# A change to a kernel

A Trainium2 kernel in raw Bass. Each change is traced through the code before it is run; then its result is given, and at the end why.

## The inputs

The reference program's inputs, by name, type and shape:

~~~text
L0_attn_hidden_states: float32 [4, 1024, 256]
L0_attn_Wq: float32 [256, 256]
L0_attn_Wk: float32 [256, 128]
L0_attn_Wv: float32 [256, 128]
L0_attn_Wo: float32 [256, 256]
L0_ffn_w1: float32 [1024, 256]
L0_ffn_b1: float32 [1024]
L0_ffn_w2: float32 [256, 1024]
L0_ffn_b2: float32 [256]
~~~

## The kernel

This version passes the check below. Parts that the changes do not touch are left out, as marked.

~~~python
from contextlib import ExitStack
import concourse.bass as bass
from concourse import mybir
F32 = mybir.dt.float32
F32R = mybir.dt.float32r
BF16 = mybir.dt.bfloat16
I32 = mybir.dt.int32
ALU = mybir.AluOpType
ACT = mybir.ActivationFunctionType
AX_X = mybir.AxisListType.X
RMAX = bass.bass_isa.ReduceOp.max
P = 128
WIN = 128
# ... lines 14 to 20 stand in the diff
TC = CH // P
def kernel_program(nc, x, Wq, Wk, Wv, Wo, w1, b1, w2, b2, out):
    B, S, D = x.shape
    F = w1.shape[0]
    T = S // P
    NC = S // CH
    KD = D // P
    FT = F // P
    H, HD = 16, D // 16
    KVH = Wk.shape[1] // HD
    REP = H // KVH
    QT = H * HD // P
    HT = P // HD
    NQ = 4
# ... lines 35 to 37 left out
    KROWS = NPART * HD
    SHIFT_ROWS = 3
    KEEPN = max(1, int(KEEP * S))
    VW = HD + 1
    assert (KD, QT, NC, T, KVH * HD) == (2, 2, 2, 8, P)
    STEPS = [(c, g, kb) for c in range(NC) for g in range(H // NQ) for kb in range(TC * (c + 1))]
    NSTEP = len(STEPS)
    NG = NC * H // NQ
    GROUP_END = [max(i for i, (c, g, _) in enumerate(STEPS) if c * (H // NQ) + g == n) for n in range(NG)]
    C1 = GROUP_END[H // NQ - 1] + 1
# ... lines 48 to 51 left out
        c, _, kb = STEPS[i]
        return TC * c <= kb + 1 < TC * (c + 1)
    def spans(i):
        c, _, kb = STEPS[i]
        lo = P * max(0, kb - TC * c)
        return lo, min(CH, max(lo, P * (kb + 2 - TC * c)))
    with ExitStack() as ctx:
        def sb(name, shape, dt=F32):
            return ctx.enter_context(nc.sbuf_tensor(name, shape, dt))
        def sem(name):
            s = ctx.enter_context(nc.semaphore(name))
            sems.append(s)
            return s
        sems = []
        ident = sb("ident", [P, P])
        ones = sb("ones", [P, P])
        before = sb("before", [P, P], BF16)
        after = sb("after", [P, P], BF16)
# ... lines 70 to 77 left out
        b2_bc = sb("b2_bc", [P, D])
# ... lines 79 to 81 left out
        shift = sb("shift", [P, 1])
        exact_flag = sb("exact_flag", [P, 1], I32)
        xn = sb("xn", [P, T, D])
        xT_hi = sb("xT_hi", [P, KD, S], F32R)
        xT_lo = sb("xT_lo", [P, KD, S], F32R)
# ... lines 87 to 92 left out
        near_mask = sb("near_mask", [P, T, P], BF16)
        mask_ident = sb("mask_ident", [P, P], BF16)
        key_bias = sb("key_bias", [P, T])
        landmark = sb("landmark", [P, T])
# ... lines 97 to 104 stand in the diff
        attT = sb("attT", [P, QT, CH])
        den = sb("den", [P, P])
        rden = den
        rden_bc = sb("rden_bc", [P, QT, CH])
        resid = sb("resid", [P, CH])
        stats = sb("stats", [P, T, 6])
        mv = sb("mv", [P, T, 2])
        root_in = sb("root_in", [P, T + 1])
        root = sb("root", [P, T + 1])
        root_t = sb("root_t", [P, T + 1])
# ... lines 115 to 133 stand in the diff
        w_nat = scratch[:, 0:KD * NW].rearrange("p (k n) -> p k n", k=KD)
        wk_rep = scratch[:, KD * NW:KD * NW + KD * D].rearrange("p (k n) -> p k n", k=KD)
        gram = scratch[:, KD * (NW + D):KD * (NW + D) + D]
        sc_ps = ctx.enter_context(nc.psum_tensor("sc_ps", [P, 4, CH], F32))
        att_ps = ctx.enter_context(nc.psum_tensor("att_ps", [P, 2, CH], F32))
        aux_ps = ctx.enter_context(nc.psum_tensor("aux_ps", [P, 2, CH], F32))
        dve_chain, act_chain, pool_chain = sem("dve_chain"), sem("act_chain"), sem("pool_chain")
        w1_in, w2_in, wqkv_in, wo_in, b_in, x_in = (sem(n) for n in ("w1_in", "w2_in", "wqkv_in", "wo_in", "b_in", "x_in"))
        consts_done, wabs_done, wtotal_done, tern_done, wT_done = (
            sem(n) for n in ("consts_done", "wabs_done", "wtotal_done", "tern_done", "wT_done"))
        wnat_split, gram_done, gram_sum_done, bound_sum_done, bound_ps_done, bound_max_done, bound_root_done = (
            sem(n) for n in ("wnat_split", "gram_done", "gram_sum_done", "bound_sum_done", "bound_ps_done",
                             "bound_max_done", "bound_root_done"))
        aux_done = sem("aux_done")
# ... lines 148 to 163 stand in the diff
            def f(ins):
                counter[0] += 1
                ins.then_inc(chain, 1)
                eng.wait_ge(chain, counter[0])
            return f
        def clear_semaphores():
            with nc.Block(no_gpsimd_drain=True) as block:
                @block.sync
                def _(sp):
                    lo = min(s.num for s in sems)
                    assert [s.num for s in sems] == list(range(lo, lo + len(sems)))
                    sp.sem_clear(range(lo, lo + len(sems)))
        with nc.Block(no_gpsimd_drain=True) as block:
            @block.sync
            def _(sp):
                sp.dma_start(w1_nat, w1.rearrange("(t p) d -> p t d", p=P)).then_inc(w1_in, 16)
                sp.dma_start(w2_nat, w2.rearrange("(t p) f -> p t f", p=P)).then_inc(w2_in, 16)
                sp.dma_start(b1_sb[:, :], b1.rearrange("(t p) -> p t", p=P), allow_slow_non_contiguous=True).then_inc(b_in, 16)
                sp.dma_start(b2_bc[0:1, :], b2.rearrange("(a n) -> a n", a=1)).then_inc(b_in, 16)
                sp.wait_ge(b_in, 32)
                sp.wait_ge(x_in, 16)
            @block.scalar
            def _(act):
                act.dma_start(w_nat[:, :, 0:D], Wq.rearrange("(k p) n -> p k n", p=P)).then_inc(wqkv_in, 16)
                act.dma_start(w_nat[:, :, D:D + P], Wk.rearrange("(k p) n -> p k n", p=P)).then_inc(wqkv_in, 16)
# ... lines 189 to 310 left out
        def row_maxima():
# ... lines 312 to 343 left out
            with nc.Fori(0, T) as t:
                with nc.Block(no_gpsimd_drain=True) as block:
# ... lines 346 to 357 left out
                    def _(dve):
# ... lines 359 to 363 left out
                        for h in range(H):
                            dve.wait_ge(sc_done, h + 1)
                            ps = sc_ps[:, 2 * (h % 2):2 * (h % 2) + 2, :].rearrange("p a n -> p (a n)")
                            dve.tensor_tensor(masked, ps, mask, ALU.add).then_inc(masked_done, 1)
                            dve.wait_ge(masked_done, h + 1)
                            lk(dve.tensor_reduce(row_max[:, h:h + 1], masked, AX_X, ALU.max))
                        dve.tensor_scalar(row_max, row_max, -1.0, None, ALU.mult).then_inc(max_done, 1)
# ... lines 371 to 374 left out
                        dve.tensor_tensor(parts[:, 2, :], left, parts[:, 1, :], ALU.subtract).then_inc(max_split, 1)
                    @block.scalar
                    def _(act):
                        act.wait_ge(max_row_done, 1)
                        act.activation(parts[:, 0, :], aux_ps[0:H, 0, 0:P], ACT.Copy).then_inc(aux_first, 1)
                    @block.sync
                    def _(sp):
                        sp.wait_ge(max_split, 1)
                        for r in range(SHIFT_ROWS):
                            sp.dma_start(q_stack[KROWS + r:KROWS + r + 1, :, bass.ds(t * P, P)],
# ... lines 385 to 415 stand in the diff
                return [(n,) + j[1:] for n, j in enumerate(jobs) if lo <= j[0] < hi]
            bank_of, used = [], [0, 0]
            for j in jobs:
                if j[1] == "ffn_down" and j[3]:
                    bank_of.append(bank_of[-1])
                    continue
                bank = sum(used) % 2
# ... lines 423 to 425 left out
            with nc.Block(no_gpsimd_drain=True) as block:
                @block.sync
                def _(sp):
                    def stack_q(c):
                        cs = slice(c * CH, (c + 1) * CH)
                        for i in range(NPART):
                            for m in range(QT):
                                sp.dma_start(q_stack[i * HD:(i + 1) * HD, m * HT:(m + 1) * HT, cs],
                                             q_parts[:, m, QPART[i], cs]).then_inc(stack_in[c], 16)
# ... lines 435 to 456 stand in the diff
                                sp.dma_start(rden_bc[:, m, s * P:(s + 1) * P],
                                             src.unsqueeze(1).to_broadcast([HT, HD, P])).then_inc(rden_in, 16)
# ... lines 459 to 486 stand in the diff
                        stack_q(0)
                    if prep:
                        sp.wait_ge(stack_in[0], 16 * NPART * QT)
                        sp.wait_ge(kstack_in, 16 * NPART)
                @block.tensor
                def _(pe):
                    def job(n, kind, *a):
                        bank, before_it = bank_of[n]
                        ps = aux_ps[:, bank, :]
                        if before_it and not (kind == "ffn_down" and a[1]):
                            pe.wait_ge(aux_free[bank], before_it)
                        if kind == "ffn_up":
                            c, f, _ = a
                            for k in range(KD):
                                for part in (xT_hi, xT_lo):
                                    last = pe.matmul(ps, w1T[:, k, f * P:(f + 1) * P], part[:, k, c * CH:(c + 1) * CH],
                                                     start=(k == 0 and part is xT_hi), stop=(k == KD - 1 and part is xT_lo))
# ... lines 504 to 518 stand in the diff
                                                 start=(k == 0), stop=(k == KD - 1))
                        elif kind == "transpose":
                            k, c = a
                            pe.wait_ge(xn_done, TC * (c + 1))
                            for q in range(TC):
                                last = pe.transpose(ps[:, q * P:(q + 1) * P], xn[:, c * TC + q, k * P:(k + 1) * P], ident[:, :])
                        elif kind in ("k_proj", "q_proj"):
                            m, c = a if kind == "q_proj" else (QT, a[0])
                            pe.wait_ge(xT_done, KD * NC)
                            ws, xs = slice(m * P, (m + 1) * P), slice(c * CH, (c + 1) * CH)
                            mms = [(w, xp, k) for k in range(KD) for w, xp in ((wqkv_hi, xT_hi), (wqkv_hi, xT_lo), (wqkv_lo, xT_hi))]
                            for i, (w, xp, k) in enumerate(mms):
                                last = pe.matmul(ps, w[:, k, ws], xp[:, k, xs], start=(i == 0), stop=(i == len(mms) - 1))
                        elif kind == "v_proj":
                            for q in range(TC):
                                t = a[0] * TC + q
                                mms = [(xp, w, k) for k in range(KD) for xp, w in ((xT_hi, wqkv_hi), (xT_lo, wqkv_hi), (xT_hi, wqkv_lo))]
# ... lines 536 to 551 stand in the diff
                                t = a[0] * TC + q
                                last = pe.transpose(ps[:, q * P:(q + 1) * P], score[:, t:t + 1].to_broadcast([P, P]), ident[:, :])
                        elif kind == "dilate":
                            pe.wait_ge(lm_done, 1)
                            for i in range(3):
                                last = pe.matmul(ps[:, 0:T], band[:, i, :], lm_pad[:, i:i + T], start=(i == 0), stop=(i == 2))
                        last.then_inc(aux_done, 1)
                    def scores(i, u):
# ... lines 560 to 567 stand in the diff
                                pe.wait_ge(exp_done, 2 * (i - 1) + u + 1)
                            for hh in range(2):
                                h = g * NQ + 2 * u + hh
                                last = pe.matmul(sc_ps[:, 2 * u + hh, lo:CH], k_stack[0:KROWS + SHIFT_ROWS, h // REP, kb * P:(kb + 1) * P],
                                                 q_stack[0:KROWS + SHIFT_ROWS, h, c * CH + lo:(c + 1) * CH], start=True, stop=(near == lo))
                            if near > lo:
                                first = 0 if has_tri(i) else kb + 1
                                end = kb + 2 if has_local(i) else 1
                                for hh in range(2):
                                    last = pe.matmul(sc_ps[:, 2 * u + hh, lo:near], mask_ident[:, :], near_mask[:, first:end:kb + 1, :],
                                                     start=False, stop=True)
                            last.then_inc(sc_done, 1)
                    def values(i):
# ... lines 581 to 590 left out
                        last.then_inc(pv_done, 1)
# ... lines 592 to 611 left out
                def _(act):
                    def job(n, kind, *a):
                        bank, before_it = bank_of[n]
                        ps = aux_ps[:, bank, :]
                        if kind == "ffn_up":
# ... lines 617 to 623 stand in the diff
                            act.wait_ge(aux_done, n + 1)
                            act.activation(xT_hi[:, k, c * CH:(c + 1) * CH], ps, ACT.Copy).then_inc(aux_first, 1)
                        elif kind in ("k_proj", "q_proj"):
                            dst = k_parts[:, 0, a[0] * CH:(a[0] + 1) * CH] if kind == "k_proj" else \
                                q_parts[:, a[0], 0, a[1] * CH:(a[1] + 1) * CH]
                            act.wait_ge(aux_done, n + 1)
                            if main and kind == "q_proj":
                                act.wait_ge(stack_in[1], 16 * NPART * QT)
                            act.activation(dst, ps, ACT.Copy).then_inc(aux_first, 1)
                        elif kind == "v_proj":
                            act.wait_ge(aux_done, n + 1)
                            for q in range(TC):
                                t = a[0] * TC + q
                                last = act.activation(v_sb[:, t, 0:KVH * VW].rearrange("p (j w) -> p j w", w=VW)[:, :, 0:HD],
                                                      ps[:, q * P:(q + 1) * P].rearrange("p (j d) -> p j d", d=HD), ACT.Copy)
                            last.then_inc(aux_free[bank], 1)
                        elif kind == "score_row":
                            act.wait_ge(aux_done, n + 1)
# ... lines 642 to 656 stand in the diff
                            act.wait_ge(sc_done, 2 * i + u + 1)
                            us = slice(2 * u, 2 * u + 2)
                            if near > lo:
                                last = act.activation(probs[:, i % 3, us, lo:near], sc_ps[:, us, lo:near], ACT.Exp,
                                                      bias=shift[:, 0:1], scale=HD ** -0.5)
                            if near < CH:
                                last = act.activation(probs[:, i % 3, us, near:CH], sc_ps[:, us, near:CH], ACT.Exp,
                                                      bias=key_bias[:, kb:kb + 1], scale=HD ** -0.5)
                            last.then_inc(exp_done, 1)
# ... lines 666 to 671 stand in the diff
                            exps(i)
# ... lines 673 to 694 stand in the diff
                    def rsqrt(m):
                        v, y, t = root_in[:, 0:m], root[:, 0:m], root_t[:, 0:m]
                        lk(dve.tensor_scalar(y.bitcast(I32), v.bitcast(I32), -0.5, 1597463007.0, ALU.mult, ALU.add))
                        lk(dve.tensor_scalar(v, v, -0.5, None, ALU.mult))
                        for _ in range(3):
                            lk(dve.tensor_tensor(t, v, y, ALU.mult))
                            lk(dve.tensor_tensor(t, t, y, ALU.mult))
# ... lines 702 to 734 stand in the diff
                            m = c * KD + k
# ... lines 736 to 749 stand in the diff
                            part = [(k_parts[:, r, c * CH:(c + 1) * CH] if kind == "k_proj" else
                                     q_parts[:, a[0], r, c * CH:(c + 1) * CH]) for r in range(3)]
                            dve.wait_ge(aux_first, first + 1)
                            ins = dve.tensor_tensor(resid[:, :], ps, part[0], ALU.subtract)
                            ins.then_inc(aux_free[bank], 1)
                            dve.wait_ge(aux_free[bank], before_it + 1)
                            lk(dve.tensor_copy(part[1], resid[:, :]))
                            ins = dve.tensor_tensor(part[2], resid[:, :], part[1], ALU.subtract)
                            if kind == "q_proj":
                                ins.then_inc(q_split, 1)
# ... lines 760 to 780 stand in the diff
                                dve.wait_ge(x_in, 16)
                            lk(dve.bn_stats(stats[:, k, :], xn[:, k, :]))
                            lk(dve.bn_aggr(mv[:, k, :], stats[:, k, :]))
                        elif k == T:
                            lk(dve.tensor_scalar(root_in[:, 0:T], mv[:, :, 1], LN_EPS, None, ALU.add))
                            rsqrt(T)
                            lk(dve.tensor_copy(rstd[:, :], root[:, 0:T]))
                    def normalise_x(t):
                        dve.tensor_scalar(xn[:, t, :], xn[:, t, :], mv[:, t, 0:1], rstd[:, t:t + 1], ALU.subtract, ALU.mult).then_inc(xn_done, 1)
# ... lines 790 to 803 stand in the diff
                    def rank(t):
                        if t == 0:
                            dve.wait_ge(score_done, 1)
# ... lines 807 to 820 stand in the diff
                            dve.tensor_scalar(lm_pad[:, 1:T + 1], score_t[:, :], float(KEEPN), None, ALU.is_lt).then_inc(lm_done, 1)
                    def group_out(n):
                        dve.wait_ge(pv_done, GROUP_END[n] + 1)
# ... lines 824 to 837 stand in the diff
                        for k in range(T):
                            normalise_x(k)
                    for j in jobs_at(-9, 0):
                        job(*j)
                    for i in range(last_step + 1 if not main else NSTEP + LAG):
                        for j in jobs_at(i - 0.5, i):
                            job(*j)
                        for j in jobs_at(i, i + 0.5):
                            job(*j)
                        if main:
# ... lines 848 to 884 stand in the diff
    import numpy as _np
    import concourse.bacc as _bacc
    from concourse import mybir as _mybir
    from concourse.bass_utils import run_bass_kernel_spmd as _run
# ... lines 889 to 899 left out
~~~

## The check

Each version is built for the chip and then run in the instruction-level simulator with its race detector on. The run must end, and the outputs must be finite and agree with the reference within bounds. A version can fail by a data race, a semaphore race, a deadlock, NaN or inf, wrong values, a read of memory that it has not written, or a refusal by the build. The simulator fills memory that was never written with NaN and refuses most reads of bytes that still belong to an earlier tile. The race detector takes semaphore waits and drains, with what follows from them, as order. Queue order serves between TensorE's matmuls and transposes, except in the row-tile case below; on another engine it does not order a compute instruction's write after an earlier compute instruction's read, whatever the distance. It also counts as data races, when nothing orders them, two engines on one PSUM bank and 32-partition quadrant, reads included; two matmuls from different row tiles of one tiling mode into one bank and quadrant; and two Pool instructions in which different Q7 cores both read or both write the same 16 partitions, the cores being counted from each operand's start partition. A wait on an engine's compute instruction covers its earlier compute instructions. Most reads of SBUF or PSUM bytes last written under another tensor's name are refused, padding included.

## Change 1, to the kernel above

~~~diff
--- before.py
+++ after.py
@@ -14,7 +14,6 @@
 KEEP, ALPHA, HOPS = 0.33, 0.7, 2
 NEG = 10000.0
 LN_EPS, DIV_EPS = 1e-5, 1e-6
-EXP_MAX = 88.0
 MASK_UNIT = 200.0
 BOUND_MAX = 32.0
 CH = 512
@@ -97,8 +96,6 @@
         hid = sb("hid", [P, 2, CH])
         h_hi = sb("h_hi", [P, FT, CH], F32R)
         h_lo = sb("h_lo", [P, FT, CH], F32R)
-        zbuf = sb("zbuf", [P, D])
-        ebuf = sb("ebuf", [P, D])
         gate = sb("gate", [P, TC, D])
         prod = sb("prod", [P, D])
         att_raw = sb("att_raw", [P, CH])
@@ -115,19 +112,17 @@
         rstd = sb("rstd", [P, T])
         ssq = sb("ssq", [P, T + 1])
         norm = sb("norm", [P, T + 1])
-        colsum = sb("colsum", [P, KD, NC])
-        mean = sb("mean", [P, KD])
-        mean_sq = sb("mean_sq", [P, KD])
-        mean_hl = sb("mean_hl", [P, KD, 2], F32R)
-        dots = sb("dots", [P, 2 * T + 2])
+        dots = sb("dots", [P, T])
         score = sb("score", [P, T])
         score_t = sb("score_t", [P, T])
         count = sb("count", [P, T, 4])
         lm_pad = sb("lm_pad", [P, T + 2], BF16)
         score_row = rden_bc[:, :, :].rearrange("p a n -> p (a n)")
         junk = resid[:, :].bitcast(BF16)
+        mean_row = prod
         w1_nat = probs[:, 0].rearrange("p a n -> p (a n)").rearrange("p (t d) -> p t d", d=D)
         w2_nat = probs[:, 1].rearrange("p a n -> p (a n)").rearrange("p (t f) -> p t f", f=F)
+        x_prev = hid[:, :, :].rearrange("p a n -> p (a n)").rearrange("p (t d) -> p t d", d=D)
         head_block = hid[:, 0, 0:P]
         w_tmp = probs[:, 2].rearrange("p a n -> p (a n)")
         scratch = q_parts[:, :, :, :].rearrange("p a b n -> p (a b n)").bitcast(F32)
@@ -148,16 +143,16 @@
         aux_free = [sem("aux_free0"), sem("aux_free1")]
         aux_first = sem("aux_first")
         var_done, std_root, xn_done, xT_done = (sem(n) for n in ("var_done", "std_root", "xn_done", "xT_done"))
-        mean_done, norm_in, norm_root, score_done, row_done, lm_done = (
-            sem(n) for n in ("mean_done", "norm_in", "norm_root", "score_done", "row_done", "lm_done"))
+        dots_done, score_done, row_done, lm_done = (
+            sem(n) for n in ("dots_done", "score_done", "row_done", "lm_done"))
         stack_in = [sem("stack_in0"), sem("stack_in1")]
         kstack_in, q_split = sem("kstack_in"), sem("q_split")
-        commit_done, mask_done = sem("commit_done"), sem("mask_done")
         sc_done, exp_done, pv_done = (sem(n) for n in ("sc_done", "exp_done", "pv_done"))
         att_out, att_in, rden_done, rden_in, attT_done = (
             sem(n) for n in ("att_out", "att_in", "rden_done", "rden_in", "attT_done"))
-        hid_split, z_done, ez_done, prod_done, y_done, xres_in, y_out = (
-            sem(n) for n in ("hid_split", "z_done", "ez_done", "prod_done", "y_done", "xres_in", "y_out"))
+        hid_split, hi_done, hid_split_pool, z_done, gate_done, prod_done, y_done, xres_in, y_out = (
+            sem(n) for n in ("hid_split", "hi_done", "hid_split_pool", "z_done", "gate_done", "prod_done", "y_done", "xres_in", "y_out"))
+        xprev_in = sem("xprev_in")
         masked_done, max_done, max_row_done, max_split, max_in = (
             sem(n) for n in ("masked_done", "max_done", "max_row_done", "max_split", "max_in"))
         def link(eng, chain, counter):
@@ -385,31 +380,38 @@
                                          parts[:, r, :]).then_inc(max_in, 16)
                         sp.wait_ge(max_in, 16 * SHIFT_ROWS)
                 clear_semaphores()
-        def jobs_of(main, prep):
+        def jobs_of(main, prep, prev):
             jobs = []
+            n_prev = TC if prev else 0
+            if prev:
+                jobs += [(4 + t // 2, "out_proj", TC + t, t) for t in range(TC)]
             if main:
-                jobs += [(1 + 2 * (2 * t + half), "ffn_down", t, half) for t in range(TC) for half in range(2)]
+                jobs += [(at, "ffn_down", i // 2, i % 2) for i, at in enumerate(FFN_DOWN_AT)]
                 jobs += [(C1 - 0.5, "ffn_up", 1, f, f) for f in range(FT)]
-                jobs += [(C1 + at, "out_proj", t) for t, at in enumerate((11, 13, 15, 16))]
+                jobs += [(C1 + at, "out_proj", t, n_prev + t) for t, at in enumerate((11, 13, 15, 16))]
                 jobs += [(C1 + 18 + 2 * t + half, "ffn_down", TC + t, half) for t in range(TC) for half in range(2)]
-                jobs += [(NSTEP + 5, "out_proj", TC + t) for t in range(TC)]
+            if main and not prep:
+                jobs += [(NSTEP + 5, "out_proj", TC + t, n_prev + TC + t) for t in range(TC)]
             if prep:
                 s = C1 if main else 0
                 jobs += [(s + 1 + KD * c + k, "transpose", k, c) for c in range(NC) for k in range(KD)]
                 jobs += [(s + 5 + c, "k_proj", c) for c in range(NC)]
-                jobs += [(s + 7, "mean_dot")]
+                jobs += [(s + 5, "mean_row")]
                 jobs += [(s + at, "q_proj", m, c) for (m, c), at in zip(((0, 0), (1, 0), (0, 1), (1, 1)), (8, 10, 12, 14))]
                 jobs += [(s + 17, "score_row", i) for i in range(2)]
                 jobs += [(s + 28, "dilate")]
                 jobs += [(NSTEP + 3, "v_proj", i) for i in range(2)]
                 jobs += [(NSTEP + 4, "ffn_up", 0, f, f + (FT if main else 0)) for f in range(FT)]
             return sorted(jobs, key=lambda j: j[0])
+        FFN_DOWN_AT = (6, 7, 9, 10, 11, 12, 13, 14)
         RANK_AT = 19
-        def turn(b, main, prep, x_next):
+        LN_AT = 5
+        def turn(b, main, prep, prev, x_next):
             if main:
                 with nc.If(exact != 0):
                     row_maxima()
-            jobs = jobs_of(main, prep)
+            jobs = jobs_of(main, prep, prev)
+            n_prev = TC if prev else 0
             S0 = C1 if main else 0
             last_step = NSTEP + 5
             def jobs_at(lo, hi):
@@ -435,22 +437,18 @@
                     def stack_k():
                         for i in range(NPART):
                             sp.dma_start(k_stack[i * HD:(i + 1) * HD, :, :], k_parts[:, KPART[i], :]).then_inc(kstack_in, 16)
-                    if main:
-                        stack_q(1)
-                    if prep and main:
-                        sp.dma_start(xn[:, :, :], x_next.rearrange("(t p) d -> p t d", p=P)).then_inc(x_in, 16)
                     def att_group(n):
                         c, g = n // (H // NQ), n % (H // NQ)
                         sp.wait_ge(att_out, n + 1)
-                        if c == 1 and g == 0:
-                            sp.wait_ge(aux_done, 1 + max(i for i, j in enumerate(jobs) if j[1] == "out_proj" and j[2] < TC))
+                        if g == 0 and (c == 1 or prev):
+                            sp.wait_ge(aux_done, 1 + [i for i, j in enumerate(jobs) if j[1] == "out_proj"][n_prev - 1 + c * TC])
                         h = g * NQ
                         for q in range(NQ):
                             row = (h % HT + q) * HD
                             sp.dma_start(attT[row:row + HD, h // HT, :], att_raw[32 * q:32 * q + HD, :]).then_inc(att_in, 16)
                         sp.dma_start(den[h * TC:(h + NQ) * TC, :], att_raw[HD:P:32, :]).then_inc(att_in, 16)
-                    def spread_rden(c):
-                        sp.wait_ge(rden_done, c + 1)
+                    def spread_rden(turn_no):
+                        sp.wait_ge(rden_done, turn_no + 1)
                         for m in range(QT):
                             for s in range(TC):
                                 src = rden[m * HT * TC + s:(m + 1) * HT * TC:TC, :]
@@ -459,28 +457,44 @@
                     if main:
                         xb = x[b].rearrange("(t p) d -> p t d", p=P)
                         ob = out[b].rearrange("(t p) d -> p t d", p=P)
+                        if prev:
+                            xp = x[b - 1].rearrange("(t p) d -> p t d", p=P)
+                            op = out[b - 1].rearrange("(t p) d -> p t d", p=P)
+                            spread_rden(0)
+                            sp.dma_start(x_prev, xp[:, TC:T, :]).then_inc(xprev_in, 16)
+                        if prep:
+                            sp.dma_start(xn[:, :, :], x_next.rearrange("(t p) d -> p t d", p=P)).then_inc(x_in, 16)
+                        stack_q(1)
+                        if prev:
+                            sp.wait_ge(y_done, TC)
+                            sp.dma_start(op[:, TC:T, :], x_prev).then_inc(y_out, 16)
                         for n in range(4):
                             att_group(n)
-                        spread_rden(0)
+                        spread_rden(int(prev))
+                        x_end = TC if prep else T
                         if prep:
                             sp.wait_ge(aux_done, n_transposes[-1] + 1)
-                        sp.dma_start(xn[:, :, :], xb).then_inc(xres_in, 16)
+                            sp.wait_ge(dots_done, T)
+                        sp.dma_start(xn[:, 0:x_end, :], xb[:, 0:x_end, :]).then_inc(xres_in, 16)
                         att_group(4)
                         if prep:
                             sp.wait_ge(q_split, 2)
                             stack_q(0)
                         att_group(5)
-                        sp.wait_ge(y_done, TC)
+                        sp.wait_ge(y_done, n_prev + TC)
                         sp.dma_start(ob[:, 0:TC, :], xn[:, 0:TC, :]).then_inc(y_out, 16)
                         att_group(6)
                         if prep:
                             sp.wait_ge(sc_done, 2 * NSTEP)
                             stack_k()
                         att_group(7)
-                        spread_rden(1)
-                        sp.wait_ge(y_done, 2 * TC)
-                        sp.dma_start(ob[:, TC:T, :], xn[:, TC:T, :]).then_inc(y_out, 16)
-                        sp.wait_ge(y_out, 32)
+                        if prep:
+                            sp.wait_ge(att_in, 16 * (NQ + 1) * NG)
+                        else:
+                            spread_rden(prev + 1)
+                            sp.wait_ge(y_done, n_prev + 2 * TC)
+                            sp.dma_start(ob[:, TC:T, :], xn[:, TC:T, :]).then_inc(y_out, 16)
+                        sp.wait_ge(y_out, 16 * (prev + 1 + (not prep)))
                     else:
                         sp.wait_ge(q_split, QT * NC)
                         stack_k()
@@ -504,15 +518,16 @@
                         elif kind == "ffn_down":
                             t, half = a
                             if t >= TC:
-                                pe.wait_ge(hid_split, FT)
+                                pe.wait_ge(hid_split, FT // 2)
+                                pe.wait_ge(hid_split_pool, FT // 2)
                             q = t % TC
                             for f in range(half * FT // 2, (half + 1) * FT // 2):
                                 for part in (h_hi, h_lo):
                                     last = pe.matmul(ps[:, 0:D], part[:, f, q * P:(q + 1) * P], w2T[:, f, :],
                                                      start=(f == 0 and part is h_hi), stop=(f == FT - 1 and part is h_lo))
                         elif kind == "out_proj":
-                            t, = a
-                            pe.wait_ge(attT_done, t // TC + 1)
+                            t, u = a
+                            pe.wait_ge(attT_done, u // TC + 1)
                             q = t % TC
                             for k in range(KD):
                                 last = pe.matmul(ps[:, 0:D], attT[:, k, q * P:(q + 1) * P], wo_sb[:, k, :],
@@ -536,16 +551,9 @@
                                 for i, (xp, w, k) in enumerate(mms):
                                     last = pe.matmul(ps[:, q * P:(q + 1) * P], xp[:, k, t * P:(t + 1) * P], w[:, k, D + P:NW],
                                                      start=(i == 0), stop=(i == len(mms) - 1))
-                        elif kind == "mean_dot":
-                            pe.wait_ge(mean_done, 1)
+                        elif kind == "mean_row":
                             for t in range(T):
-                                for k in range(KD):
-                                    for part in (xT_hi, xT_lo):
-                                        pe.matmul(ps[:, 2 * t:2 * t + 2], part[:, k, t * P:(t + 1) * P], mean_hl[:, k, :],
-                                                  start=(k == 0 and part is xT_hi), stop=(k == KD - 1 and part is xT_lo))
-                            for k in range(KD):
-                                last = pe.matmul(ps[:, 2 * T:2 * T + 1], ones[:, :], mean_sq[:, k:k + 1],
-                                                 start=(k == 0), stop=(k == KD - 1))
+                                last = pe.matmul(ps[:, 0:D], ones[:, :], xn[:, t, :], start=(t == 0), stop=(t == T - 1))
                         elif kind == "score_row":
                             pe.wait_ge(score_done, 1)
                             for q in range(TC):
@@ -560,8 +568,6 @@
                         c, g, kb = STEPS[i]
                         if i == C1 and u == 0:
                             pe.wait_ge(stack_in[1], 16 * NPART * QT)
-                        if i == 0 and u == 0:
-                            pe.wait_ge(mask_done, 1)
                         lo, near = spans(i)
                         if True:
                             if i >= 1:
@@ -617,7 +623,9 @@
                             c, f, u = a
                             act.wait_ge(aux_done, n + 1)
                             if u >= 2:
-                                act.wait_ge(hid_split, u - 1)
+                                act.wait_ge([hid_split, hid_split_pool][u % 2], u // 2)
+                            if u == 0 and prev:
+                                act.wait_ge(y_out, 16)
                             act.activation(hid[:, u % 2, :], ps, ACT.Gelu, bias=b1_sb[:, f:f + 1]).then_inc(aux_free[bank], 1)
                         elif kind == "transpose":
                             k, c = a
@@ -642,15 +650,12 @@
                             act.activation(score_row[:, a[0] * CH:(a[0] + 1) * CH], ps, ACT.Copy).then_inc(row_done, 1)
                             act.wait_ge(row_done, a[0] + 1)
                             act.sem_inc(aux_free[bank], 1)
-                        elif kind == "ffn_down" and a[1]:
-                            t = a[0]
-                            act.wait_ge(z_done, t + 1)
-                            act.activation(ebuf[:, :], ebuf[:, :], ACT.Exp, scale=-1.0).then_inc(ez_done, 1)
+                    def gates(c):
+                        act.wait_ge(z_done, TC * (c + 1))
+                        act.activation(gate[:, :, :], gate[:, :, :], ACT.Silu).then_inc(gate_done, 1)
                     def exps(i):
                         c, g, kb = STEPS[i]
                         lo, near = spans(i)
-                        if i == 0:
-                            act.wait_ge(commit_done, 1)
                         if i >= 3:
                             act.wait_ge(pv_done, i - 2)
                         for u in range(2):
@@ -666,6 +671,8 @@
                     for j in jobs_at(-9, 0):
                         job(*j)
                     for i in range(NSTEP if main else last_step + 1):
+                        if main and i == C1:
+                            gates(0)
                         for j in jobs_at(i - 0.5, i):
                             job(*j)
                         if main:
@@ -673,22 +680,28 @@
                         for j in jobs_at(i, i + 0.5):
                             job(*j)
                     if main:
+                        gates(1)
                         for j in jobs_at(NSTEP - 0.5, 999):
                             job(*j)
                 @block.gpsimd
                 def _(pool):
-                    def residual(t):
-                        if t == 0:
+                    def residual(t, u):
+                        if u == 0 and prev:
+                            pool.wait_ge(xprev_in, 16)
+                        if u == n_prev:
                             pool.wait_ge(xres_in, 16)
-                        pool.wait_ge(prod_done, t + 1)
-                        pool.tensor_tensor(xn[:, t, :], xn[:, t, :], prod[:, :], ALU.add).then_inc(y_done, 1)
-                    if main:
-                        for i in range(NSTEP):
-                            for _, kind, *a in jobs_at(i - 0.5, i + 0.5):
-                                if kind == "out_proj":
-                                    residual(a[0])
-                        for t in range(TC, T):
-                            residual(t)
+                        pool.wait_ge(prod_done, u + 1)
+                        x_tile = x_prev[:, t - TC, :] if u < n_prev else xn[:, t, :]
+                        pool.tensor_tensor(x_tile, x_tile, prod[:, :], ALU.add).then_inc(y_done, 1)
+                    def split_rest(f, u):
+                        pool.wait_ge(hi_done, u // 2 + 1)
+                        pool.tensor_tensor(h_lo[:, f, :], hid[:, u % 2, :], h_hi[:, f, :].bitcast(F32),
+                                           ALU.subtract).then_inc(hid_split_pool, 1)
+                    for _, kind, *a in jobs_at(-9, 999):
+                        if kind == "out_proj":
+                            residual(*a)
+                        if kind == "ffn_up" and a[2] % 2:
+                            split_rest(*a[1:])
                 @block.vector
                 def _(dve):
                     lk = link(dve, dve_chain, [0])
@@ -702,33 +715,39 @@
                             lk(dve.scalar_tensor_tensor(y, t, 1.5, y, ALU.add, ALU.mult))
                     def commit():
                         lk(dve.tensor_scalar(key_bias[:, :], landmark[:, :], -1.0, NEG, ALU.add, ALU.mult))
-                        dve.tensor_scalar(key_bias[:, :], key_bias[:, :], shift[:, 0:1], None, ALU.add).then_inc(commit_done, 1)
+                        lk(dve.tensor_scalar(key_bias[:, :], key_bias[:, :], shift[:, 0:1], None, ALU.add))
                         lk(dve.tensor_scalar(near_mask[:, 0, :], before[:, :], MASK_UNIT, None, ALU.mult))
                         for t in range(T - 1):
                             last = dve.tensor_scalar(near_mask[:, t + 1, :], before[:, :], landmark[:, t:t + 1], -MASK_UNIT, ALU.max, ALU.mult)
                         lk(last)
-                        dve.tensor_scalar(near_mask[:, 1:T, :], near_mask[:, 1:T, :], MASK_UNIT, None, ALU.add).then_inc(mask_done, 1)
+                        dve.tensor_scalar(near_mask[:, 1:T, :], near_mask[:, 1:T, :], MASK_UNIT, None, ALU.add)
                     def job(n, kind, *a):
                         bank, before_it = bank_of[n]
                         ps = aux_ps[:, bank, :]
                         if kind == "ffn_up":
                             c, f, u = a
                             dve.wait_ge(aux_free[bank], before_it + 1)
-                            lk(dve.tensor_copy(h_hi[:, f, :], hid[:, u % 2, :]))
-                            dve.tensor_tensor(h_lo[:, f, :], hid[:, u % 2, :], h_hi[:, f, :].bitcast(F32), ALU.subtract).then_inc(hid_split, 1)
+                            ins = dve.tensor_copy(h_hi[:, f, :], hid[:, u % 2, :])
+                            if u % 2:
+                                ins.then_inc(hi_done, 1)
+                            else:
+                                lk(ins)
+                                dve.tensor_tensor(h_lo[:, f, :], hid[:, u % 2, :], h_hi[:, f, :].bitcast(F32), ALU.subtract).then_inc(hid_split, 1)
                         elif kind == "ffn_down" and a[1]:
                             t = a[0]
                             dve.wait_ge(aux_done, n + 1)
-                            lk(dve.tensor_tensor(zbuf[:, :], ps[:, 0:D], b2_bc[:, :], ALU.add))
+                            dve.tensor_tensor(gate[:, t % TC, :], ps[:, 0:D], b2_bc[:, :], ALU.add).then_inc(z_done, 1)
+                            dve.wait_ge(z_done, t + 1)
                             dve.sem_inc(aux_free[bank], 1)
-                            dve.tensor_scalar(ebuf[:, :], zbuf[:, :], -EXP_MAX, None, ALU.max).then_inc(z_done, 1)
                         elif kind == "out_proj":
-                            t, = a
+                            t, u = a
                             dve.wait_ge(aux_done, n + 1)
-                            if t >= 1:
-                                dve.wait_ge(y_done, t)
+                            if u >= 1:
+                                dve.wait_ge(y_done, u)
+                            if u >= n_prev and t % TC == 0:
+                                dve.wait_ge(gate_done, t // TC + 1)
                             dve.tensor_tensor(prod[:, :], ps[:, 0:D], gate[:, t % TC, :], ALU.mult).then_inc(prod_done, 1)
-                            dve.wait_ge(prod_done, t + 1)
+                            dve.wait_ge(prod_done, u + 1)
                             dve.sem_inc(aux_free[bank], 1)
                         elif kind == "transpose":
                             k, c = a
@@ -736,14 +755,8 @@
                             dve.wait_ge(aux_first, m + 1)
                             dve.tensor_tensor(xT_lo[:, k, c * CH:(c + 1) * CH], ps,
                                               xT_hi[:, k, c * CH:(c + 1) * CH].bitcast(F32), ALU.subtract).then_inc(xT_done, 1)
-                            dve.tensor_reduce(colsum[:, k, c:c + 1], ps, AX_X, ALU.add).then_inc(aux_free[bank], 1)
-                            if m == KD * NC - 1:
-                                dve.wait_ge(aux_free[bank], before_it + 1)
-                                lk(dve.tensor_tensor(mean[:, :], colsum[:, :, 0], colsum[:, :, 1], ALU.add))
-                                lk(dve.tensor_scalar(mean[:, :], mean[:, :], 1.0 / S, None, ALU.mult))
-                                lk(dve.tensor_copy(mean_hl[:, :, 0], mean[:, :]))
-                                lk(dve.tensor_tensor(mean_hl[:, :, 1], mean[:, :], mean_hl[:, :, 0].bitcast(F32), ALU.subtract))
-                                dve.tensor_tensor(mean_sq[:, :], mean[:, :], mean[:, :], ALU.mult).then_inc(mean_done, 1)
+                            dve.wait_ge(xT_done, m + 1)
+                            dve.sem_inc(aux_free[bank], 1)
                         elif kind in ("k_proj", "q_proj"):
                             first = KD * NC + (a[0] if kind == "k_proj" else NC + a[1] * QT + a[0])
                             c = a[0] if kind == "k_proj" else a[1]
@@ -760,21 +773,15 @@
                                 dve.wait_ge(q_split, 1 + QT * c + a[0])
                             else:
                                 lk(ins)
-                        elif kind == "mean_dot":
+                        elif kind == "mean_row":
                             dve.wait_ge(aux_done, n + 1)
-                            dve.tensor_copy(dots[:, 0:2 * T + 1], ps[:, 0:2 * T + 1]).then_inc(aux_free[bank], 1)
+                            if n_prev:
+                                dve.wait_ge(y_done, n_prev)
+                            dve.tensor_scalar(mean_row[:, :], ps[:, 0:D], 1.0 / S, None, ALU.mult).then_inc(aux_free[bank], 1)
                             dve.wait_ge(aux_free[bank], before_it + 1)
-                            dve.tensor_copy(norm[:, 0:T], ssq[:, 0:T])
-                            lk(dve.tensor_copy(norm[:, T:T + 1], dots[:, 2 * T:2 * T + 1]))
                         elif kind == "dilate":
                             dve.wait_ge(aux_done, n + 1)
                             dve.tensor_scalar(landmark[:, :], ps[:, 0:T], 1.0, None, ALU.min).then_inc(aux_free[bank], 1)
-                    def silu(t):
-                        dve.wait_ge(ez_done, t + 1)
-                        e = ebuf[:, :]
-                        lk(dve.tensor_scalar(e, e, 1.0, None, ALU.add))
-                        lk(dve.reciprocal(e, e))
-                        lk(dve.tensor_tensor(gate[:, t % TC, :], zbuf[:, :], e, ALU.mult))
                     def layer_norm(k):
                         if k < T:
                             if k == 0 and main:
@@ -790,14 +797,20 @@
                         dve.wait_ge(xn_done, t + 1)
                         lk(dve.scalar_tensor_tensor(resid[:, 0:D], xn[:, t, :], 1.0, xn[:, t, :], ALU.mult, ALU.mult,
                                                     accum_out=ssq[:, t:t + 1]))
+                    def token_dot(t):
+                        ins = dve.scalar_tensor_tensor(resid[:, 0:D], xn[:, t, :], 1.0, mean_row[:, :], ALU.mult, ALU.mult,
+                                                       accum_out=dots[:, t:t + 1])
+                        ins.then_inc(dots_done, 1)
+                        dve.wait_ge(dots_done, t + 1)
                     def token_scores():
-                        lk(dve.tensor_copy(root_in[:, :], norm[:, :]))
+                        lk(dve.scalar_tensor_tensor(resid[:, 0:D], mean_row[:, :], 1.0, mean_row[:, :], ALU.mult, ALU.mult,
+                                                    accum_out=ssq[:, T:T + 1]))
+                        lk(dve.tensor_copy(root_in[:, :], ssq[:, :]))
                         rsqrt(T + 1)
-                        lk(dve.tensor_tensor(norm[:, :], norm[:, :], root[:, :], ALU.mult))
-                        lk(dve.tensor_tensor(score_t[:, :], dots[:, 0:2 * T:2], dots[:, 1:2 * T:2], ALU.add))
+                        lk(dve.tensor_tensor(norm[:, :], ssq[:, :], root[:, :], ALU.mult))
                         lk(dve.tensor_scalar(root_t[:, 0:T], norm[:, 0:T], norm[:, T:T + 1], DIV_EPS, ALU.mult, ALU.add))
                         lk(dve.reciprocal(root_t[:, 0:T], root_t[:, 0:T]))
-                        lk(dve.tensor_tensor(score_t[:, :], score_t[:, :], root_t[:, 0:T], ALU.mult))
+                        lk(dve.tensor_tensor(score_t[:, :], dots[:, :], root_t[:, 0:T], ALU.mult))
                         lk(dve.tensor_scalar(score_t[:, :], score_t[:, :], -(1.0 - ALPHA), None, ALU.mult))
                         lk(dve.tensor_scalar(score[:, :], norm[:, 0:T], ALPHA, None, ALU.mult))
                         dve.tensor_tensor(score[:, :], score[:, :], score_t[:, :], ALU.add).then_inc(score_done, 1)
@@ -807,14 +820,14 @@
                             dve.wait_ge(row_done, 2)
                         own, at = score[:, t:t + 1], slice(t * P, (t + 1) * P)
                         if t > 0:
-                            lk(dve.tensor_scalar(junk[:, 0:t * P], score_row[:, 0:t * P], own, 0.0, ALU.is_ge, ALU.add,
-                                                 accum_out=count[:, t, 0:1]))
+                            dve.tensor_scalar(junk[:, 0:t * P], score_row[:, 0:t * P], own, 0.0, ALU.is_ge, ALU.add,
+                                              accum_out=count[:, t, 0:1])
                         if t < T - 1:
-                            lk(dve.tensor_scalar(junk[:, 0:S - (t + 1) * P], score_row[:, (t + 1) * P:S], own, 0.0, ALU.is_gt, ALU.add,
-                                                 accum_out=count[:, t, 1:2]))
-                        lk(dve.scalar_tensor_tensor(junk[:, 0:P], score_row[:, at], own, before[:, :], ALU.is_ge, ALU.mult,
+                            dve.tensor_scalar(junk[:, (t + 1) * P:S], score_row[:, (t + 1) * P:S], own, 0.0, ALU.is_gt, ALU.add,
+                                              accum_out=count[:, t, 1:2])
+                        lk(dve.scalar_tensor_tensor(junk[:, at], score_row[:, at], own, before[:, :], ALU.is_ge, ALU.mult,
                                                     accum_out=count[:, t, 2:3]))
-                        lk(dve.scalar_tensor_tensor(junk[:, 0:P], score_row[:, at], own, after[:, :], ALU.is_gt, ALU.mult,
+                        lk(dve.scalar_tensor_tensor(junk[:, at], score_row[:, at], own, after[:, :], ALU.is_gt, ALU.mult,
                                                     accum_out=count[:, t, 3:4]))
                         if t == T - 1:
                             lk(dve.tensor_reduce(score_t[:, :], count[:, :, :], AX_X, ALU.add))
@@ -824,14 +837,15 @@
                         if n >= 1:
                             dve.wait_ge(att_in, 16 * (NQ + 1) * n)
                         dve.tensor_copy(att_raw[:, :], att_ps[:, n % 2, :]).then_inc(att_out, 1)
-                    def reciprocals(c):
-                        dve.wait_ge(att_in, 16 * (NQ + 1) * (H // NQ) * (c + 1))
+                    def reciprocals(groups):
+                        if groups:
+                            dve.wait_ge(att_in, 16 * (NQ + 1) * groups)
                         dve.reciprocal(rden[0:H * TC, :], den[0:H * TC, :]).then_inc(rden_done, 1)
-                    def normalise_heads(c):
-                        dve.wait_ge(rden_in, 16 * QT * TC * (c + 1))
+                    def normalise_heads(turn_no):
+                        dve.wait_ge(rden_in, 16 * QT * TC * (turn_no + 1))
                         dve.tensor_tensor(attT[:, :, :], attT[:, :, :], rden_bc[:, :, :], ALU.mult).then_inc(attT_done, 1)
-                    if main:
-                        commit()
+                    if prev:
+                        reciprocals(0)
                     if prep and not main:
                         for k in range(T + 1):
                             layer_norm(k)
@@ -848,37 +862,41 @@
                             for n in range(NG):
                                 if GROUP_END[n] + LAG == i:
                                     group_out(n)
-                            for _, kind, *a in jobs_at(i - 1.5, i - 0.5):
-                                if kind == "ffn_down" and a[1]:
-                                    silu(a[0])
+                            if prev and i == 3:
+                                normalise_heads(0)
                             if i == C1 + 5:
-                                reciprocals(0)
+                                reciprocals(NG // 2)
                             if i == C1 + 8:
-                                normalise_heads(0)
-                            if prep and 2 <= i < T // 2 + 3:
-                                for k in range(2 * (i - 2), min(2 * (i - 2) + 2, T + 1)):
+                                normalise_heads(int(prev))
+                            if prep and LN_AT <= i < LN_AT + T // 2 + 1:
+                                for k in range(2 * (i - LN_AT), min(2 * (i - LN_AT) + 2, T + 1)):
                                     layer_norm(k)
-                            if prep and T // 2 + 3 <= i < T + 3:
-                                normalise_x(2 * (i - T // 2 - 3))
-                                normalise_x(2 * (i - T // 2 - 3) + 1)
+                            if prep and 0 <= i - LN_AT - T // 2 - 1 < T // 2:
+                                normalise_x(2 * (i - LN_AT - T // 2 - 1))
+                                normalise_x(2 * (i - LN_AT - T // 2 - 1) + 1)
                         if prep:
-                            if i == S0 + 9:
+                            if S0 + 6 <= i < S0 + 10:
+                                token_dot(2 * (i - S0 - 6))
+                                token_dot(2 * (i - S0 - 6) + 1)
+                            if i == S0 + 10:
                                 token_scores()
                             if S0 + RANK_AT <= i < S0 + RANK_AT + T:
                                 rank(i - S0 - RANK_AT)
+                    if prep:
+                        commit()
                     if main:
                         for j in jobs_at(NSTEP + LAG - 0.5, 999):
-                            if j[1] == "ffn_up" and j[3] == 4 or j[1] == "out_proj" and j[2] == TC and not prep:
-                                reciprocals(1)
                             if j[1] == "out_proj" and j[2] == TC:
-                                normalise_heads(1)
+                                reciprocals(NG)
+                                normalise_heads(prev + 1)
                             job(*j)
             clear_semaphores()
         exact = nc.values_load(exact_flag[0:1, 0:1], min_val=0, max_val=1)
-        turn(None, False, True, None)
-        with nc.Fori(0, B - 1) as b:
-            turn(b, True, True, x[b + 1])
-        turn(B - 1, True, False, None)
+        turn(None, False, True, False, None)
+        turn(0, True, True, False, x[1])
+        with nc.Fori(1, B - 1) as b:
+            turn(b, True, True, True, x[b + 1])
+        turn(B - 1, True, False, True, None)
 _INS = ["L0_attn_hidden_states", "L0_attn_Wq", "L0_attn_Wk", "L0_attn_Wv", "L0_attn_Wo",
         "L0_ffn_w1", "L0_ffn_b1", "L0_ffn_w2", "L0_ffn_b2"]
 def kernel(**inputs):
~~~

### Trace

1. Hunks in order.
- EXP_MAX, `zbuf` and `ebuf` go. The colsum/mean buffers go, and `dots` shrinks to [P,T].
- `mean_row = prod`, and `x_prev` is a view of `hid` (2*512 = 1024 = 4*256 floats).
- Semaphores: `mean_done`, `norm_in`, `norm_root`, `commit_done`, `mask_done` and `ez_done` go. `hi_done`, `hid_split_pool`, `gate_done`, `dots_done` and `xprev_in` come.
- `jobs_of`: the second-half `out_proj` moves into the next turn. `mean_row` replaces `mean_dot`, and ffn_down gets FFN_DOWN_AT.
- SP: `x_prev` load and store, reordered loads, new counts.
- PE: new waits, the `mean_row` matmul, and no mask wait.
- ACT: `gates` with Silu, and new `hid` waits.
- Pool: residuals by u, and `split_rest`.
- DVE: commit at the end, token dots, rank without two links, reciprocals by number of groups and heads by turn number.
- Turns: prep, turn 0, Fori(1, B-1), last.

2. Constants. `w1_nat` fits probs[:,0] as 2048/256, so FT = 8. c=0 has 4 groups of 4 steps, so C1 = 16; c=1 has 4 of 8, so NSTEP = 48. ffn_down half 1 takes `bank_of[-1]`, so pairs must be neighbours. Steps (6,7), (9,10), (11,12), (13,14) hold nothing else; neither do 34 to 41, since score_row is at 33 and dilate at 44. The pairs stay adjacent.

3. `x_prev` over `hid`. SP loads it at turn start; Pool waits `xprev_in` 16 and adds tiles u=0..3. SP waits `y_done` 4 and stores, adding 16 to `y_out`. The first Gelu of the turn is u=0 at step 15.5. Can it overwrite the tile during the store? `if u == 0 and prev: act.wait_ge(y_out, 16)` orders it. The second `y_out` DMA needs `y_done` 8, hence PE jobs behind ffn_up u=7, so it cannot supply that first 16. Final totals are 16, 32 and 48 for first, middle and last turns, matching `16 * (prev + 1 + (not prep))`.

4. `prod` as `mean_row`. Previous out_proj jobs run at steps 4,4,5,5, and Pool reads `prod`. DVE writes `mean_row` at step 21 after `dve.wait_ge(y_done, n_prev)`. Token dots at 22 to 25 and token_scores at 26 read it; the next `prod` write is out_proj at 27. DVE queue order would not order that write after the reads, but the linked first operation of token_scores waits for them.

5. xn reuse. PE's `mean_row` reads all eight tiles; transposes before it waited `xn_done` 8. SP now reloads tiles 0..3 after the transposes and `dots_done` 8. Could PE still be reading for `mean_row`? The dots follow DVE's wait on that job's `aux_done`, so the read has ended. Tiles TC..T are not reloaded in prep turns; the next turn gets that half in `x_prev`.

6. Carried attention half. A prep turn ends with `att_in` 16*5*8 = 640. The next turn runs `reciprocals(0)`, raising `rden_done` to 1, then spread_rden(0), normalise_heads(0) at step 3, and out_proj u=0..3 waiting `attT_done` 1. att_group(0) would overwrite `den` and `attT`; it waits for out_proj index n_prev-1 = 3. That covers both the spread's source reads (through `rden_in`) and PE's attT reads. For c=1 the index is 7, or 3 without prev. Later counts are rden 2 and 3, attT u//4+1 = 2 and 3. They agree.

7. Gates. DVE writes gate[0..3] by step 14, ACT waits `z_done` 4 at step 16, and out_proj at 27 waits `gate_done` 1. The second set is written from 35, after that wait and after `prod_done` for the last gate reader. gates(1) waits `z_done` 8. Prev out_proj read gates finished in the previous turn; overwriting starts at step 7, after their `prod_done` waits.

8. `split_rest`. u=1 waits `hi_done` 1, u=3 waits 2, u=15 waits 8. ACT at u=2 waits `hid_split` 1, at u=3 `hid_split_pool` 1, and at u=8 `hid_split` 4, so no `hid` slot is reused early. PE's `t >= TC` wait takes 4 of each, complete before u=8..15 begin. Pool touches only SBUF. Overwriting h at u=8 follows PE's ffn_down through `aux_done`, ACT and DVE, and at u=9 Pool's split also through `hi_done`.

9. End of a prep turn. The last Pool split (u=15, or u=7 in the first turn) raises `hid_split_pool` and no printed wait takes that value before `clear_semaphores`. The Block carries `no_gpsimd_drain=True`. Is Pool then unordered with the clear and with the next turn's read of `h_lo`? The printed lines do not show what the Block's exit does for Pool's compute instructions. ACT's gates(1) and DVE's last `hid_split` likewise lean on that exit. The Trainium skill states that a sequencer increment alone does not signal completion while a drain does; whether the flag removes such a drain or only one for GPSIMD's DMA cannot be settled here. It remains open.

10. commit at the end. It rewrites `key_bias` and `near_mask`, read by ACT and PE. The last group_out, at step 47+LAG, waits `pv_done` 48, which lies behind every score matmul and Exp. The removed mask and commit waits now rest on the Block boundary. `landmark` is written at step 44 and waited on. How row_maxima uses these buffers, or which it overwrites, is left out.

11. rank. `junk` has 1024 bf16 columns; the slices [0:tP], [(t+1)P:S] and [at] are disjoint, and the third operation is linked before the fourth reuses [at]. Accumulators go to separate count columns. No overlap.

12. token_scores. ssq column T holds the mean's square sum; [P,T+1] fits. rsqrt changes only root_in, so `norm = ssq * root` is the square root. LN steps 5..9 cover k=0..8, and normalise_x takes 10..13, before the transposes at 17.

13. Deadlock. SP's early `y_done` 4 needs only steps up to 5, while group_out(1) waits at 7+LAG. ACT's `y_out` wait is at 16. No cycle appears.

14. Weighing. Counts, aliases and carried buffers all close on printed waits. In the riskiest new access, the `x_prev` reuse of `hid`, the first Gelu's overwrite during the store is closed by `act.wait_ge(y_out, 16)`. The one open place is Pool's last split at the Block's end; if that exit does not order it, a semaphore race on the clear comes first. A pass is forecast, with that doubt kept.

Verdict before the run: it passes the check (chance of passing: 58 in 100).

### Result

The version failed with a semaphore race.

~~~text
SemaphoreRace: SP (I-928) clears semaphore 147:hid_split_pool from 4 to 0 but is not ordered after these increments of it, which may then land after it:
  Pool (I-605) (incremented it to 4)
~~~

## Trying a fix

Step 9 found it: Pool (I-605) is the opening turn's `split_rest` at `u` = 7, whose increment to 4 no wait takes before SP (I-928) clears. SP must wait for the full count, 4 there and 8 in later prep turns.

~~~diff
--- before.py
+++ after.py
@@ -503,4 +503,5 @@
                         sp.wait_ge(stack_in[0], 16 * NPART * QT)
                         sp.wait_ge(kstack_in, 16 * NPART)
+                        sp.wait_ge(hid_split_pool, FT // 2 * (2 if main else 1))
                 @block.tensor
                 def _(pe):
~~~

SP clears only after Pool's last split has completed, which also orders its `h_lo` write and `hid` read before the next turn. Odd `u` gives 4 increments in the opening turn and 8 with `main`, so the wait is reachable, and it holds back no work that the splits need. The last turn has PE's wait for 4. A later turn may still show a fault that the stop in the first clear hid. Chance of passing: 77 in 100.

The patched version failed with a data race.

~~~text
RaceCondition: Single-core race (core 0)
READ(landmark) without proper synchronization with prior op WRITE(landmark) which is DVE instruction #356, but this READ is only synchronized with DVE instructions through #355.
Prior Instruction I-3313 : DVE TensorScalarPtr wait:S[aux_done]>=42 out=[dt.float32@landmark_set:[[8, 128], [1, 8]]] in=[dt.float32@aux_ps_set+512:[[1024, 128], [1, 8]], 1] op0=AluOpType.min reverse0=False op1=AluOpType.bypass reverse1=False apply_transpose=False is_tensor_scalar_addr=False is_scalar_tensor_tensor=False is_tensor_tensor_scan=False negate_second_output=False  update:S[aux_free1]++1
[cut]
~~~

### A second try, on top of the first

The semaphore race is gone and a fault that it hid now shows, so the first cause and patch stand. DVE #356 (I-3313) is `dilate`'s write of `landmark`. Its `aux_done` count of 42 is turn 0's: 8 + 8 `ffn_down`, 8 `ffn_up`, 4 `out_proj`, 4 `transpose`, 2 `k_proj`, `mean_row`, 4 `q_proj`, 2 `score_row`, `dilate`. The message is cut before its reader, which is most likely `commit()`. The change moved `commit()` from the next turn's start into the same Block, where its first line reads `landmark`; the `ffn_up` waits on `aux_free` come only later, and step 10's wait does not exist. DVE must wait for its own increment. Beside the write, the wait serves every later reader, as it does in `mean_row`.

~~~diff
--- before.py
+++ after.py
@@ -784,4 +784,5 @@
                             dve.wait_ge(aux_done, n + 1)
                             dve.tensor_scalar(landmark[:, :], ps[:, 0:T], 1.0, None, ALU.min).then_inc(aux_free[bank], 1)
+                            dve.wait_ge(aux_free[bank], before_it + 1)
                     def layer_norm(k):
                         if k < T:
~~~

The count `before_it + 1` is reached by this instruction's own increment, since PE took `before_it` before filling the bank. The next increment of that semaphore needs PE to see this one, so it is ordered after the counted ones. Inside `commit()` the dependent writes are linked, and `pv_done` 48 covers the readers of `near_mask` and `key_bias`. A fault in a later turn, or in left-out lines, remains possible. Chance of passing: 80 in 100.

The patched version passed the check.

The run confirms both waits together, and the run of the first try had already shown the `hid_split_pool` race gone in the opening turn; the patched version was not run on a chip. The patch cures both faults and takes back no part of the change. DVE now waits for its own `landmark` write before it goes on. That the reader is `commit()` is inferred, since the message is cut before it; the wait covers whichever later DVE instruction reads `landmark`.

## Why change 1 failed

For the clear, the check's rule decides: waits and drains make order, and with `no_gpsimd_drain=True` neither stood between Pool's last split and `sp.sem_clear`. In turns with both flags the last value is 8 and ACT waits for at most 7, so the gap recurs there. Before the change the splits were DVE's, and Pool's `y_done` was waited for in full.

For `landmark`, the rule is that a later DVE instruction may not rely on queue order to read what an earlier one wrote. It needs a wait on the writer or on a later DVE compute instruction, or what follows from such a wait, or a drain. Before the change the Block boundary stood between `dilate` and `commit()`.

A chip can be harmed. The Trainium skill's PSUM page says sequencer instructions wait only for dispatch, while engine-attached increments fire on completion. A late increment would leave 1, letting the next turn's u = 3 Gelu overwrite `hid` early (not run). For `landmark`, harm on a chip is not shown: the Trainium skill's VectorE page says that one intervening DVE op removed the stale read it measured, and `group_out` copies between `dilate` and `commit()`.

The trace in hindsight. Step 9 found the place, "no printed wait takes that value before `clear_semaphores`", then left it open, and step 14 forecast a pass. It allowed that the Block's exit might still cover Pool. The printed flag `no_gpsimd_drain=True` names the missing drain, and the first run showed that the exit does not supply the order.

Step 9 also put DVE's last `hid_split` on the same footing. The kernel before the change shows the difference: its first turn raised `hid_split` to 8 on DVE with ACT waiting for at most 6, and it passed. Moving a split to Pool lost what protected it.

Step 10 is false in "`landmark` is written at step 44 and waited on": the `dilate` job only increments `aux_free[bank]`, with no DVE wait after it. The second run failed on that write, and the patched version, with the wait added, passed.

Step 14 is therefore false in "Counts, aliases and carried buffers all close on printed waits": no printed wait covers Pool's last `h_lo` write of the opening turn before turn 0 reads it, and none follows the `landmark` write directly. Step 12's "rsqrt changes only root_in" is also wrong as written, since `rsqrt` writes `root` and `root_t` too; its conclusion stands because `ssq` is left alone.

To carry over. When work moves to Pool inside a Block with `no_gpsimd_drain=True`, compare the final value of each semaphore Pool increments with the highest value waited for before the clear, separately for each kind of turn; a wait on a later Pool compute instruction also covers it. When a reader moves across a Block boundary to join its writer, find the wait or drain that replaces the boundary, even on one engine.
